# A change to a kernel

A Trainium2 kernel in raw Bass. Each change is traced through the code before it is run; then its result is given, and at the end why.

## The kernel

This version passes the check below. Parts that the changes do not touch are left out, as marked.

~~~python
from contextlib import ExitStack
import numpy as np
import concourse.bass as bass
from concourse import mybir
ALU = mybir.AluOpType
ACT = mybir.ActivationFunctionType
F32 = mybir.dt.float32
BF16 = mybir.dt.bfloat16
U32 = mybir.dt.uint32
I32 = mybir.dt.int32
AX_X = mybir.AxisListType.X
P = 128
D = 128
B, S = 2, 1024
NTOK = B * S
NT = NTOK // P
TPB = S // P
CH = 512
NCH = NTOK // CH
TPC = CH // P
NL = 4
LN_EPS = 1e-5
DI, DS, DTR, KC = 256, 16, 8, 4
ET = DI // P
FI, FB = 352, 16
FKT = [128, 128, 96]
XB, HB = D // FB, FI // FB
FP4_MAGIC = 1.5 * 2.0 ** 22
FP4_DOWN = 1.0 - 2.0 ** -22
NH, DH = 16, 8
L1_EPS = 1e-6
L2_SCALE = DH ** -0.5
NEG = -1.0e30
H3, D3, E3 = 8, 8, 16
LAMBDA_INIT = 0.8 - 0.6 * float(np.exp(-0.3 * 12))
L3_SCORE = float(D3) ** -0.25
L3_EPS = 1e-8
NE, FE = 8, 512
FT = FE // P
CAPACITY = 320
NBLK = (2 * NTOK + NE * (P - 1)) // P
NBUF, QBUF = 3, 6
LEAD = 1.3
NOWHERE = 1 << 20
ROUND = 1.5 * 2.0 ** 23
class Engine:
    def __init__(self, e, sem):
        self.e, self.sem, self.n, self.seen = e, sem, 0, {}
    def wait(self, *after):
        for mark in after:
            if mark is None:
                continue
            if isinstance(mark, list):
                self.wait(*mark)
                continue
            sem, value, key = mark
            if self.seen.get(key, 0) < value:
                self.e.wait_ge(sem, value)
                self.seen[key] = value
    def mark(self, ins):
        self.n += 1
        ins.then_inc(self.sem, 1)
        return (self.sem, self.n, id(self.sem))
def build_program(nc, A, out):
    with ExitStack() as top:
        _program(nc, A, out, top)
def _program(nc, A, out, top):
    def sem(name):
        return top.enter_context(nc.semaphore(name))
    def sb(name, shape, dt=F32, ctx=top):
        return ctx.enter_context(nc.sbuf_tensor("sb_" + name, shape, dt))
    PE = Engine(nc.tensor, sem("pe_done"))
    DV = Engine(nc.vector, sem("dve_done"))
    AC = Engine(nc.scalar, sem("act_done"))
    GP = Engine(nc.gpsimd, sem("pool_done"))
    SP = Engine(nc.sync, sem("sp_unused"))
    pe, dv, ac, gp, sp = nc.tensor, nc.vector, nc.scalar, nc.gpsimd, nc.sync
    def load(group_sem, pairs, eng=sp):
        for dst, src in pairs:
            eng.dma_start(dst, src).then_inc(group_sem, 16)
        return (group_sem, 16 * len(pairs), id(group_sem))
    def everyone():
        return [(E.sem, E.n, id(E.sem)) for E in (PE, DV, AC, GP)]
    ps = top.enter_context(nc.psum_tensor("ps", [P, 8, CH], F32))
    x = sb("x", [P, NT, D])
    hT = sb("hT", [P, NTOK])
    xn = sb("xn", [P, NT, D])
    ident = sb("ident", [P, P])
    modF = sb("modF", [P, NL, 4, B])
    gate = sb("gate", [P, NL, 2, B, D])
# ... lines 91 to 103 left out
    m_ident = load(sem("ld_ident"), [(ident[:], A["ident"])])
    marks = {}
# ... lines 106 to 108 left out
    for grp in ("mod", "l0", "f0", "l1", "l2", "f2", "l3"):
        names = [n for n in w if n.split("_")[1] == grp]
        marks[grp] = load(sem("ld_" + grp), [(w[n][:], A[n]) for n in names])
    fill = sem("fill")
    sp.dma_start(A["moe_y"].rearrange("(b p) r -> p b r", p=P),
                 A["c_f2_zero"].unsqueeze(1).to_broadcast([P, 2 * NT, D])).then_inc(fill, 16)
    m_fill = (fill, 16, id(fill))
    with mod_ctx as ctx:
        silb = sb("silb", [P, NL, B, P], ctx=ctx)
        gsign = sb("gsign", [P, NL, 2, B, D], ctx=ctx)
        AC.wait(marks["mod"])
        m = AC.mark(ac.activation(silc[:], w["c_mod_c"][:], ACT.Silu))
        DV.wait(m)
        m = DV.mark(dv.tensor_copy(silb[:], silc[:].unsqueeze(3).to_broadcast([P, NL, B, P])))
        PE.wait(m, marks["mod"])
        for l in range(NL):
            for j, part in enumerate((0, 1, 3, 4)):
# ... lines 126 to 129 left out
        rows = [(l, g, b, part) for l in range(NL) for g, part in ((0, 2), (1, 5)) for b in range(B)]
# ... lines 131 to 149 left out
        m_mod0 = DV.mark(dv.tensor_scalar(mod0[:, 1], mod0[:, 1], 1.0, None, ALU.add))
# ... lines 151 to 157 left out
        m_gate = DV.mark(dv.scalar_tensor_tensor(g_flat, s_flat, -1.0, g_flat, ALU.add, ALU.mult))
    m_half = GP.mark(gp.memset(half[:], -0.5))
    def fence():
        for E in (PE, DV, AC, GP, SP):
            E.wait(everyone())
    def normalise(m_x):
        DV.wait(m_x)
        for t in range(NT):
            m = DV.mark(dv.bn_stats(stats[:, t, :], x[:, t, :]))
        DV.wait(m, everyone())
        for t in range(NT):
            m = DV.mark(dv.bn_aggr(meanvar[:, t, :], stats[:, t, :]))
        GP.wait(m, m_half)
        m = GP.mark(gp.tensor_scalar(rstd[:], meanvar[:, :, 1], LN_EPS, None, ALU.add))
        GP.wait(m)
        m = GP.mark(gp.tensor_tensor(rstd[:], rstd[:], half[:], ALU.pow))
        DV.wait(m)
        out = []
        for t in range(NT):
            out.append(DV.mark(dv.tensor_scalar(xn[:, t, :], x[:, t, :], meanvar[:, t, 0:1], rstd[:, t:t + 1],
                                                ALU.subtract, ALU.mult)))
        return out
    def modulated(l, part, m_x):
        m_n = normalise(m_x)
        out = []
        for c in range(NCH):
            PE.wait(m_n[c * TPC + TPC - 1], m_ident)
            if c < 2:
                PE.wait(everyone())
            for t in range(TPC):
                i = pe.transpose(ps[:, c, t * P:(t + 1) * P], xn[:, c * TPC + t, :], ident[:])
            m = PE.mark(i)
            AC.wait(m, m_mod)
            b = c * CH // S
            out.append(AC.mark(ac.activation(hT[:, c * CH:(c + 1) * CH], ps[:, c, :], ACT.Identity,
                                             scale=modF[:, l, part * 2 + 1, b:b + 1],
                                             bias=modF[:, l, part * 2, b:b + 1])))
        return out
    def layer0_mixer(m_x, ctx):
        m_h = modulated(0, 0, m_x)
        wi, wx, wdt, wo = w["w_l0_in"], w["w_l0_x"], w["w_l0_dt"], w["w_l0_out"]
        vec, alog = w["w_l0_vec"], w["w_l0_alog"]
        xp = sb("xp", [P, ET, B, KC - 1 + S], ctx=ctx)
        gz = sb("gz", [P, ET, NTOK], ctx=ctx)
        u = sb("u", [P, ET, NTOK], ctx=ctx)
# ... lines 203 to 210 left out
        sel = sb("sel", [3 * 2 * DS, 2 * DS, P], BF16, ctx=ctx)
        DV.wait(marks["l0"], m_gate)
        m = DV.mark(dv.memset(xp[:, :, :, 0:KC - 1], 0.0))
        m_sel = DV.mark(dv.tensor_copy(sel[:], w["c_l0_sel"][:].unsqueeze(2).to_broadcast([96, 2 * DS, P])))
        for b in range(B):
            m_wog = DV.mark(dv.tensor_tensor(wog[:, b], wo[:], gate[:, 0, 0, b, :].unsqueeze(1).to_broadcast([P, ET, D]),
                                             ALU.mult))
        AC.wait(marks["l0"])
        m = AC.mark(ac.activation(negA[:], alog[:], ACT.Exp))
        DV.wait(m, m_ident)
        m_negA = DV.mark(dv.tensor_scalar(negA[:], negA[:], -1.0, None, ALU.mult))
        for et in range(ET):
            m_skip = DV.mark(dv.tensor_scalar(skip[:, et, :], ident[:], vec[:, et, 6:7], None, ALU.mult))
        free = [None] * 8
        m_xz = {}
        k = 0
        PE.wait(marks["l0"])
        for e in range(2 * ET):
            for c in range(NCH):
# ... lines 230 to 260 left out
        for c in range(NCH):
# ... lines 262 to 266 left out
                          start=e == 0, stop=e == ET - 1)
            for e in range(ET):
                t = pe.matmul(ps[32:64, 2 + bank, :], wx[:, e, DTR:DTR + 2 * DS], u[:, e, c * CH:(c + 1) * CH],
                              start=e == 0, stop=e == ET - 1)
            m = PE.mark(t)
            DV.wait(m)
            m_dtr = DV.mark(dv.tensor_scalar(dtr[:, c * CH:(c + 1) * CH], ps[0:DTR, bank, :], 0.0, 1.0,
                                             ALU.max, ALU.min))
            free[bank] = DV.mark(dv.tensor_copy(bcr[:, c * CH:(c + 1) * CH], ps[32:64, 2 + bank, :]))
            PE.wait(m_dtr)
            for e in range(ET):
                bank2 = 4 + 2 * (c % 2) + e
                PE.wait(free[bank2])
# ... lines 280 to 301 left out
        DV.wait(m)
        m_dtu = DV.mark(dv.tensor_tensor(dtu[:], dt[:], u[:], ALU.mult))
        SL = 4
        dA = sb("dA", [P, SL, CH], ctx=ctx)
        hs = sb("hs", [P, SL, CH], ctx=ctx)
        gs = sb("gs", [P, SL, CH], ctx=ctx)
        cs = sb("cs", [P, 2, S], ctx=ctx)
        NHF = S // CH
        NB_ = 3
        steps = [(b, n, e, hf) for b in range(B) for n in range(DS) for e in range(ET) for hf in range(NHF)]
        per_b = len(steps) // B
        m_b, m_dA, m_in, m_scan, m_gs, m_acc, m_cs = {}, {}, {}, {}, {}, {}, {}
        m_c = [free[3]]
        m_y0 = {}
        m_out = []
        def c_rows(k, hf):
            b, n = divmod(k, DS)
            PE.wait(m_sel, m_p, m_c[0])
            m = PE.mark(pe.matmul(ps[:, 3, :], sel[:, DS + n, :], bc3[:, b * S + hf * CH:b * S + (hf + 1) * CH],
                                  start=True, stop=True))
            AC.wait(m, m_gs.get((k - 1) * ET * NHF - 1))
            m_c[0] = m_cs[k, hf] = AC.mark(ac.activation(cs[:, k % 2, hf * CH:(hf + 1) * CH], ps[:, 3, :], ACT.Copy))
        def b_row(q):
            b, n, e, hf = steps[q]
            PE.wait(m_sel, m_p, m_scan.get(q - NB_), free[q % NB_])
            m_b[q] = PE.mark(pe.matmul(ps[:, q % NB_, :], sel[:, n, :], bc3[:, b * S + hf * CH:b * S + (hf + 1) * CH],
                                       start=True, stop=True))
        def decay(q):
            b, n, e, hf = steps[q]
            t0 = b * S + hf * CH
            AC.wait(m_dtu, m_negA, m_scan.get(q - SL))
            m_dA[q] = AC.mark(ac.activation(dA[:, q % SL, :], dt[:, e, t0:t0 + CH], ACT.Exp, scale=negA[:, e, n:n + 1]))
        def inputs_(q):
            b, n, e, hf = steps[q]
            t0 = b * S + hf * CH
            DV.wait(m_b[q], m_dtu)
            m_in[q] = DV.mark(dv.tensor_tensor(ps[:, q % NB_, :], dtu[:, e, t0:t0 + CH], ps[:, q % NB_, :], ALU.mult))
        def scan(q):
            b, n, e, hf = steps[q]
            DV.wait(m_in[q], m_dA[q], m_gs.get(q - SL), m_scan.get(q - 1) if hf else None)
            init = hs[:, (q - 1) % SL, CH - 1:CH] if hf else 0.0
            m_scan[q] = DV.mark(dv.tensor_tensor_scan(hs[:, q % SL, :], dA[:, q % SL, :], ps[:, q % NB_, :], init,
                                                      ALU.mult, ALU.add))
        def times_c(q):
            b, n, e, hf = steps[q]
            k = b * DS + n
            GP.wait(m_scan[q], m_cs[k, hf], m_acc.get(q - SL))
            m_gs[q] = GP.mark(gp.tensor_tensor(gs[:, q % SL, :], hs[:, q % SL, :], cs[:, k % 2, hf * CH:(hf + 1) * CH],
                                               ALU.mult))
        def accumulate(q):
            b, n, e, hf = steps[q]
            PE.wait(m_gs[q])
            m_acc[q] = PE.mark(pe.matmul(ps[:, 4 + e * NHF + hf, :], ident[:], gs[:, q % SL, :], start=False,
                                         stop=n == DS - 1))
        def y_start(b):
            PE.wait(m_skip, m_u[0, b], m_u[1, b], m_y0.get(b - 1), free[4], free[5], free[6], free[7])
            for e in range(ET):
                for hf in range(NHF):
                    t0 = b * S + hf * CH
                    pe.matmul(ps[:, 4 + e * NHF + hf, :], skip[:, e, :], u[:, e, t0:t0 + CH], start=True, stop=False)
        def y_take(b):
            for e in range(ET):
                DV.wait(m_acc[(b + 1) * per_b - 1])
                m_y0[b] = DV.mark(dv.tensor_scalar(
                    u[:, e, b * S:(b + 1) * S], ps[:, 4 + e * NHF:4 + (e + 1) * NHF, :].rearrange("p a n -> p (a n)"),
                    0.0, 1.0, ALU.max, ALU.min))
        def y_out(b):
            for e in range(ET):
                dst = u[:, e, b * S:(b + 1) * S]
                DV.wait(m_y0[b], m_gz)
                m = DV.mark(dv.tensor_tensor(dst, dst, gz[:, e, b * S:(b + 1) * S], ALU.mult))
                DV.wait(m)
                m_y = DV.mark(dv.tensor_scalar(dst, dst, 0.0, 1.0, ALU.max, ALU.min))
            for hf in range(NHF):
                PE.wait(m_y, m_wog, m_c[0])
                for t in range(TPC):
                    t0 = b * S + hf * CH + t * P
                    for e in range(ET):
                        i = pe.matmul(ps[:, 3, t * P:(t + 1) * P], u[:, e, t0:t0 + P], wog[:, b, e, :],
                                      start=e == 0, stop=e == ET - 1)
                m = PE.mark(i)
                xs = x[:, b * TPB + hf * TPC:b * TPB + (hf + 1) * TPC, :]
                DV.wait(m)
                m_c[0] = DV.mark(dv.tensor_tensor(xs, xs, ps[:, 3, :].rearrange("p (t d) -> p t d", t=TPC), ALU.add))
                m_out.append(m_c[0])
        NQ, LAG = len(steps), 3
# ... lines 388 to 409 left out
                    b = (q - LAG) // per_b
                    y_take(b)
                    if b + 1 < B:
                        y_start(b + 1)
                    y_out(b)
        return m_out
    def fp4(src, dst, rows, nb, tmp, small, m):
        n = nb * FB
        sc, rs = small[0:rows, 0, 0:nb], small[0:rows, 1, 0:nb]
        v, e = tmp[0:rows, 0, 0:n], tmp[0:rows, 1, 0:n]
        blk = lambda a: a.rearrange("p (k i) -> p k i", i=FB)
        wide = lambda a: a.unsqueeze(2).to_broadcast([rows, nb, FB])
        DV.wait(m)
        m = DV.mark(dv.tensor_reduce(sc, blk(src), AX_X, ALU.max, apply_absolute_value=True))
        DV.wait(m)
        m = DV.mark(dv.tensor_scalar(sc, sc, 1.0 / 6.0, 1e-12, ALU.mult, ALU.max))
        DV.wait(m)
        m = DV.mark(dv.reciprocal(rs, sc))
        DV.wait(m)
        m = DV.mark(dv.tensor_scalar(rs, rs, FP4_DOWN, None, ALU.mult))
        DV.wait(m)
        m = DV.mark(dv.tensor_tensor(blk(v), blk(src), wide(rs), ALU.mult))
        DV.wait(m)
        m = DV.mark(dv.tensor_scalar(e.bitcast(U32), v.bitcast(U32), 0x7F800000, None, ALU.bitwise_and))
        DV.wait(m)
        m = DV.mark(dv.tensor_scalar(e, e, 1.0, FP4_MAGIC, ALU.max, ALU.mult))
        DV.wait(m)
        m = DV.mark(dv.tensor_tensor(v, v, e, ALU.add))
        DV.wait(m)
        m = DV.mark(dv.tensor_tensor(v, v, e, ALU.subtract))
        DV.wait(m)
        return DV.mark(dv.tensor_tensor(blk(dst), blk(v), wide(sc), ALU.mult))
    def layer0_ffn(m_x, ctx):
        wgu, wdn = w["w_f0_gu"], w["w_f0_dn"]
        G = 4
        tmp = sb("f0_tmp", [P, 2, G * FI], ctx=ctx)
        small = sb("f0_small", [P, 2, G * HB], ctx=ctx)
        wq = sb("f0_wq", [P, 6, D], ctx=ctx)
        wguT = sb("f0_wguT", [P, 2, FI], ctx=ctx)
        wdq = sb("f0_wdq", [P, FI], ctx=ctx)
        wdT = sb("f0_wdT", [P, B, 3, D], ctx=ctx)
        hm = sb("f0_hm", [P, NT, D], ctx=ctx)
        xqT = sb("f0_xqT", [P, 2, P], ctx=ctx)
        sg = sb("f0_sg", [P, 2, FI], ctx=ctx)
        hh = sb("f0_hh", [P, 2, G, FI], ctx=ctx)
        hqT = sb("f0_hqT", [P, 2, 3, P], ctx=ctx)
        m_w = marks["f0"]
        for k in range(6):
            r = FKT[k % 3]
            m_w = fp4(wgu[0:r, k, :], wq[0:r, k, :], r, XB, tmp, small, m_w)
        PE.wait(everyone(), m_w, m_ident)
        for k in range(6):
            r = FKT[k % 3]
            i = pe.transpose(ps[:, k // 3, (k % 3) * P:(k % 3) * P + r], wq[0:r, k, :], ident[0:r, 0:r])
        m = PE.mark(i)
        DV.wait(m)
        m_gu = DV.mark(dv.tensor_copy(wguT[:], ps[:, 0:2, 0:FI]))
        m_w = fp4(wdn[:], wdq[:], P, HB, tmp, small, m_w)
        PE.wait(m_w)
        for k in range(3):
            i = pe.transpose(ps[0:FKT[k], 2, k * P:(k + 1) * P], wdq[:, k * P:k * P + FKT[k]], ident[:])
        m = PE.mark(i)
        DV.wait(m, m_gate)
        for b in range(B):
            for k in range(3):
                r = FKT[k]
                m_dn = DV.mark(dv.tensor_tensor(wdT[0:r, b, k, :], ps[0:r, 2, k * P:(k + 1) * P], gate[0:r, 0, 1, b, :],
                                                ALU.mult))
        m_n = normalise(m_x)
        m_q = []
        for g in range(NT // G):
            b = g * G // TPB
            hg = hm[:, g * G:(g + 1) * G, :]
            DV.wait(m_n[g * G + G - 1], m_mod0)
            bc = lambda k: mod0[:, k, b, :].unsqueeze(1).to_broadcast([P, G, D])
            m = DV.mark(dv.tensor_tensor(hg, xn[:, g * G:(g + 1) * G, :], bc(1), ALU.mult))
            DV.wait(m)
            m = DV.mark(dv.tensor_tensor(hg, hg, bc(0), ALU.add))
            flat = hg.rearrange("p t d -> p (t d)")
            m_q.append(fp4(flat, flat, P, G * XB, tmp, small, m))
        m_out = []
        free = {}
        m_xq, m_gu2, m_hh = {}, {}, {}
        for g in range(NT // G):
            for j in range(G):
                t = g * G + j
                PE.wait(m_q[g], m_xq.get(t - 1))
                m = PE.mark(pe.transpose(ps[:, 0, 0:P], hm[:, t, :], ident[:]))
                AC.wait(m, m_gu2.get(t - 2))
                m_xq[t] = AC.mark(ac.activation(xqT[:, t % 2, :], ps[:, 0, 0:P], ACT.Copy))
                PE.wait(m_xq[t], m_gu, m_hh.get(t - 1))
                pe.matmul(ps[:, 1, 0:FI], xqT[:, t % 2, :], wguT[:, 0, :], start=True, stop=True)
                m_gu2[t] = PE.mark(pe.matmul(ps[:, 2, 0:FI], xqT[:, t % 2, :], wguT[:, 1, :], start=True, stop=True))
                AC.wait(m_gu2[t], m_hh.get(t - 2))
                m = AC.mark(ac.activation(sg[:, t % 2, :], ps[:, 1, 0:FI], ACT.Silu))
                DV.wait(m, free.get(("hh", g - 2)))
                m_hh[t] = DV.mark(dv.tensor_tensor(hh[:, g % 2, j, :], sg[:, t % 2, :], ps[:, 2, 0:FI], ALU.mult))
            hf = hh[:, g % 2].rearrange("p t n -> p (t n)")
            m_hq = fp4(hf, hf, P, G * HB, tmp, small, m_hh[g * G + G - 1])
            PE.wait(free.get("down"))
            for j in range(G):
                t = g * G + j
                PE.wait(m_hq, free.get(("tp", t - 1)))
                for k in range(3):
                    i = pe.transpose(ps[0:FKT[k], 3, k * P:(k + 1) * P], hh[:, g % 2, j, k * P:k * P + FKT[k]], ident[:])
                m = PE.mark(i)
                free["hh", g] = m
                AC.wait(m, free.get(("dn", t - 2)))
                AC.mark(ac.activation(hqT[:, t % 2, 0:2, :], ps[:, 3, 0:2 * P].rearrange("p (k n) -> p k n", k=2), ACT.Copy))
                m = AC.mark(ac.activation(hqT[0:FKT[2], t % 2, 2, :], ps[0:FKT[2], 3, 2 * P:3 * P], ACT.Copy))
                free["tp", t] = m
                PE.wait(m, m_dn)
                for k in range(3):
                    i = pe.matmul(ps[:, 4, j * P:(j + 1) * P], hqT[0:FKT[k], t % 2, k, :],
                                  wdT[0:FKT[k], t // TPB, k, :], start=k == 0, stop=k == 2)
                free["dn", t] = m = PE.mark(i)
            xs = x[:, g * G:(g + 1) * G, :]
            DV.wait(m)
            free["down"] = DV.mark(dv.tensor_tensor(xs, xs, ps[:, 4, :].rearrange("p (t d) -> p t d", t=G), ALU.add))
            m_out.append(free["down"])
        return m_out
    def layer1_mixer(m_x, ctx):
        m_h = modulated(1, 0, m_x)
        wq, wkv, wo = w["w_l1_q"], w["w_l1_kv"], w["w_l1_o"]
        brow, bq = w["w_l1_rows"], w["w_l1_bq"]
        decc, decr, blk = w["c_l1_decc"], w["c_l1_decr"], w["c_l1_blk"]
# ... lines 536 to 545 left out
        eps = sb("l1_eps", [P, 1], ctx=ctx)
        DV.wait(marks["l1"], m_gate)
        m_1 = [DV.mark(dv.memset(ones[:], 1.0)), DV.mark(dv.memset(v[:, :, D:D + 1], 1.0)),
               DV.mark(dv.memset(eps[:], L1_EPS))]
# ... lines 550 to 553 left out
        for c in range(NCH):
            PE.wait(m_h[c], marks["l1"], everyone() if c == 0 else None)
            m = PE.mark(pe.matmul(ps[:, 4 + c, :], wq[:], hT[:, c * CH:(c + 1) * CH], start=True, stop=True))
            AC.wait(m, marks["l1"])
            m = AC.mark(ac.activation(qf[:, c * CH:(c + 1) * CH], ps[:, 4 + c, :], ACT.Relu, bias=bq[:, 0:1]))
            GP.wait(m, marks["l1"])
            o = c * CH % S
            m_qf.append(GP.mark(gp.tensor_tensor(qf[:, c * CH:(c + 1) * CH], qf[:, c * CH:(c + 1) * CH],
                                                 decr[:, o:o + CH], ALU.mult)))
        free = {}
        m_kv = {}
        for t in range(NT):
            bank = t % 4
            PE.wait(free.get(bank), m_1)
            pe.matmul(ps[:, bank, 0:2 * D], hT[:, t * P:(t + 1) * P], wkv[:], start=True, stop=False)
            m = PE.mark(pe.matmul(ps[:, bank, 0:2 * D], ones[:], brow[0:1, 0:2 * D], start=False, stop=True))
# ... lines 570 to 601 left out
        m_out = []
        for c in range(NCH):
            b = c * CH // S
            PE.wait(m_o[c], m_w, m)
            for j in range(TPC):
                t = c * TPC + j
# ... lines 608 to 614 left out
    def layer1_ffn(m_x, ctx):
# ... lines 616 to 619 left out
        th = sb("l1_th", [P, NT, D], ctx=ctx)
        PE.wait(everyone())
        m = PE.mark(pe.matmul(ps[:, 4, 0:D], wf[:, 1, :], wf[:, 0, :], start=True, stop=True))
        DV.wait(m)
# ... lines 624 to 628 left out
        m_w = DV.mark(dv.tensor_copy(w123[:], ps[:, 4, 0:D]))
        m_h = modulated(1, 1, m_x)
        m_out = []
        for c in range(NCH):
            b = c * CH // S
            PE.wait(m_h[c], m_w, m_1)
            for j in range(TPC):
                t = c * TPC + j
# ... lines 637 to 647 left out
    def layer2_mixer(m_x, ctx):
# ... lines 649 to 652 left out
        R = 9 * DH
        HG = 4
# ... lines 655 to 661 left out
        VR = DH + 1
# ... lines 663 to 679 left out
        free = {}
# ... lines 681 to 697 left out
        def split(u, i):
            c, j = units[u]
            cs_ = slice(c * CH, (c + 1) * CH)
            AC.wait(m_raw[u])
            m_p[j, c] = m = AC.mark(ac.activation(parts[:, j, i, cs_], raw[j][:, cs_], ACT.Copy))
            if i < 2:
                E_, e_ = (GP, gp) if j == 0 else (DV, dv)
                E_.wait(m)
                m_raw[u] = E_.mark(e_.tensor_tensor(raw[j][:, cs_], raw[j][:, cs_], parts[:, j, i, cs_], ALU.subtract))
# ... lines 707 to 722 left out
        NSET = B * NH // HG
# ... lines 724 to 726 left out
        def spill_parts(b):
            SP.wait([m_p[j, c] for j in range(2) for c in range(b * 2, b * 2 + 2)])
            for j in range(2):
                for d in range(3):
                    sp.dma_start(spill[j, :, d, :, b * S:(b + 1) * S], parts[:, j, d, b * S:(b + 1) * S]).then_inc(sp_sem[b], 16)
            m_spill[b] = (sp_sem[b], 96, id(sp_sem[b]))
# ... lines 733 to 813 left out
                def products(e, kt, width):
                    PE.wait(m_ex[e], bank_free[ob])
                    for g in range(HG):
                        v0 = ((b * TPB + kt) * NH + h0 + g) * VR
                        tt = pe.matmul(ps[32 * g:32 * g + 32, ob, CH - width:CH], v[:, v0:v0 + 32],
                                       pT[:, e % 2, g, 0:width], start=kt == 0, stop=kt == n_kt - 1,
                                       skip_group_check=True)
                    m_pv[e] = PE.mark(tt)
# ... lines 822 to 851 left out
                def back(m_copy=m_copy, ob=ob, t0=b * TPB + qc * TPC, h0=h0):
                    PE.wait(m_copy)
                    for t in range(TPC):
                        tt = pe.transpose(ps[:, ob, t * P:(t + 1) * P], oT[:, 0, t * P:(t + 1) * P], ident[:])
                    m_oT[0] = m = PE.mark(tt)
                    DV.wait(m)
                    src = ps[:, ob, :].rearrange("p (t g r) -> p t g r", t=TPC, g=HG)[:, :, :, 0:DH + 1]
                    bank_free[ob] = DV.mark(dv.tensor_copy(o[:, t0:t0 + TPC, h0:h0 + HG, :], src))
                to_tokens.append(back)
            m_s2[s] = m_pv[e]
        MAX_COST = HG * (sum((t + 1) * P for t in range(TPB)) + 100 * (TPB + TPB // 2))
        OUT_COST = sum(4 * ((qc + 1) * CH - max(qc * CH, kt * P)) for qc in range(S // CH) for kt in range((qc + 1) * TPC))
# ... lines 864 to 899 left out
        return project(m, m_w, wog, x_of=None)
    def project(m_on, m_w, wog, x_of=None):
# ... lines 902 to 919 left out
    def layer3_mixer(m_x, ctx):
        m_h = modulated(3, 0, m_x)
        wqkv, wo, vec, lamv, rope = w["w_l3_qkv"], w["w_l3_o"], w["w_l3_vec"], w["w_l3_lam"], w["c_l3_rope"]
        NQ = 2 * H3
# ... lines 924 to 927 left out
        sc = sb("l3_sc", [P, NT, 2, H3, H3], ctx=ctx)
# ... lines 929 to 934 left out
        hf = sb("l3_hf", [P, NT * H3], ctx=ctx)
# ... lines 936 to 949 left out
        free = {}
# ... lines 951 to 982 left out
        wide = stf.unsqueeze(2).to_broadcast([P, NT * 2 * H3, H3])
# ... lines 984 to 1044 left out
        wide = lambda a_: a_.unsqueeze(2).to_broadcast([P, NT, NE])
# ... lines 1046 to 1073 left out
        m_w = DV.mark(dv.tensor_tensor(top8[:, :, 0:2], top8[:, :, 0:2], s1[:].unsqueeze(2).to_broadcast([P, NT, 2]),
                                       ALU.mult))
# ... lines 1076 to 1084 left out
        blk = sb(tag + "_blk", [P, 4, NE], ctx=ctx)
# ... lines 1086 to 1098 left out
        flat = ohb[:].rearrange("p k t e -> p (k t e)")
# ... lines 1100 to 1153 left out
    def slot_tables(ctx, tag, slot, m_slot, top8, m_w, at_off):
        blk = sb(tag + "_sblk", [P, 2, NT], ctx=ctx)
# ... lines 1156 to 1160 left out
        tmp = sb(tag + "_tmp", [P, NBLK], ctx=ctx)
# ... lines 1162 to 1173 left out
        HT = NT // 2
# ... lines 1175 to 1209 left out
    def experts(m_x, ctx, l, tag, gw, w_in, w_up, w_out, func, capacity, m_weights):
        m_h = modulated(l, 1, m_x)
        h_rows, ysum = A["moe_h"], A["moe_y"]
        rows = sb(tag + "_rows", [P, 2, NT, D], ctx=ctx)
# ... lines 1214 to 1218 left out
        oh, top8, m_oh, m_w = softmax_top2(gw, ctx, tag, m_h)
# ... lines 1220 to 1231 left out
        tok, row, wt, m_tok, m_row, m_wt = slot_tables(ctx, tag, slot, m_slot, top8, m_w,
                                                              (rows[:, 1], xn))
        GP.wait(m_tok, m_row, m_fill, (put, 16 * NCH, id(put)))
        PE.wait(m_weights, m_owner, everyone())
        AC.wait(everyone())
        DV.wait(everyone())
        s_in = [sem(f"{tag}_in{j}") for j in range(QBUF)]
        s_out = [sem(f"{tag}_out{j}") for j in range(NBUF)]
        s_tr, s_x, s_up, s_act, s_gated, s_ht, s_hc, s_dn, s_y = (
            sem(f"{tag}_{n}") for n in ("tr", "x", "up", "act", "gated", "ht", "hc", "dn", "y"))
        def past(e, sem_, i, k, back=0):
            if not isinstance(i, int) or k - back >= 0:
                e.wait_ge(sem_, i * QBUF + (k - back + 1))
        def past_dma(e, sems, i, k, back=0):
            if not isinstance(i, int) or k - back >= 0:
                n = len(sems)
                e.wait_ge(sems[(k - back) % n], (i * (QBUF // n) + ((k - back) // n + 1)) * 16)
        def fetch(k):
            past(gp, s_tr, 0, k, QBUF)
            gp.indirect_dma_start(in_q[:, k % QBUF, :], None, h_rows,
                                  bass.IndirectOffsetOnAxis(ap=tok[:, k:k + 1], axis=0)).then_inc(s_in[k % QBUF], 16)
        def transpose_in(i, k):
            past_dma(pe, s_in, i, k)
            past(pe, s_x, i, k, 1)
            pe.transpose(ps[:, 6, 0:P], in_q[:, k % QBUF, 0:D], ident[:]).then_inc(s_tr, 1)
        def copy_in(i, k):
            past(ac, s_tr, i, k)
            past(ac, s_up, i, k, NBUF)
            ac.activation(xT[:, k % NBUF, :], ps[:, 6, 0:P], ACT.Copy).then_inc(s_x, 1)
        def up(i, k):
            e = pe.value_load(owner[0:1, bass.ds(i * QBUF + k, 1)], min_val=0, max_val=NE - 1)
            past(pe, s_x, i, k)
            past(pe, s_gated, i, k, 2)
            bank = 2 * (k % 2)
            m = pe.matmul(ps[:, bank, :], xT[:, k % NBUF, :], w_in[:, bass.ds(e, 1), :], start=True, stop=True)
            if w_up is not None:
                m = pe.matmul(ps[:, bank + 1, :], xT[:, k % NBUF, :], w_up[:, bass.ds(e, 1), :], start=True, stop=True)
            m.then_inc(s_up, 1)
        def act(i, k):
            past(ac, s_up, i, k)
            past(ac, s_ht, i, k, NBUF)
            ac.activation(hid[:, k % NBUF, :], ps[:, 2 * (k % 2), :], func).then_inc(s_act if w_up is not None else s_gated, 1)
        def gated(i, k):
            past(dv, s_act, i, k)
            dv.tensor_tensor(hid[:, k % NBUF, :], hid[:, k % NBUF, :], ps[:, 2 * (k % 2) + 1, :],
                             ALU.mult).then_inc(s_gated, 1)
        def transpose_hid(i, k):
            past(pe, s_gated, i, k)
            past(pe, s_hc, i, k, 1)
            for f in range(FT):
                m = pe.transpose(ps[:, 4, f * P:(f + 1) * P], hid[:, k % NBUF, f * P:(f + 1) * P], ident[:])
            m.then_inc(s_ht, 1)
        def copy_hid(i, k):
            e, eng = (ac, AC) if w_up is not None else (dv, DV)
            past(e, s_ht, i, k)
            past(e, s_dn, i, k, NBUF)
            if w_up is not None:
                m = ac.activation(hidT[:, k % NBUF, :], ps[:, 4, :], ACT.Copy)
            else:
                m = dv.tensor_copy(hidT[:, k % NBUF, :], ps[:, 4, :])
            m.then_inc(s_hc, 1)
        def down(i, k):
            e = pe.value_load(owner[0:1, bass.ds(i * QBUF + k, 1)], min_val=0, max_val=NE - 1)
            past(pe, s_hc, i, k)
            past(pe, s_y, i, k, 1)
            for f in range(FT):
                m = pe.matmul(ps[:, 7, 0:D], hidT[:, k % NBUF, f * P:(f + 1) * P],
                              w_out[:, bass.ds(e, 1), f, :], start=f == 0, stop=f == FT - 1)
            m.then_inc(s_dn, 1)
        def weigh(i, k):
            past(dv, s_dn, i, k)
            past_dma(dv, s_out, i, k, NBUF)
            dv.tensor_scalar(yb[:, k % NBUF, :], ps[:, 7, 0:D], wt[:, bass.ds(i * QBUF + k, 1)], None,
                             ALU.mult).then_inc(s_y, 1)
        def scatter(k):
            past(gp, s_y, 0, k)
            gp.indirect_dma_start(ysum, bass.IndirectOffsetOnAxis(ap=row[:, k:k + 1], axis=0),
                                  yb[:, k % NBUF, :], None, bounds_check=2 * NTOK - 1, oob_is_err=False
                                  ).then_inc(s_out[k % NBUF], 16)
        def blocks(e, parts):
            leads = [lead for _, lead in parts]
            first, last = QBUF, NBLK - max(leads)
            turns = (last - first) // QBUF
            def step(i, s):
                for part, lead in parts:
                    if not isinstance(i, int) or 0 <= s + lead < NBLK:
                        part(i, s + lead)
# ... lines 1319 to 1356 left out
    def layer2_ffn(m_x, ctx):
        return experts(m_x, ctx, 2, "f2", w["w_f2_gw"], w["w_f2_in"], w["w_f2_up"], w["w_f2_out"], ACT.Silu, CAPACITY,
                       [marks["f2i"], marks["f2o"]])
    def layer3_ffn(m_x, ctx):
        return experts(m_x, ctx, 3, "f3", w["w_l3_gw"], w["w_f3_in"], None, w["w_f3_out"], ACT.Gelu, None, marks["f3"])
    fence()
    m = m_x
    stages = [layer0_mixer, layer0_ffn, layer1_mixer, layer1_ffn, layer2_mixer, layer2_ffn, layer3_mixer, layer3_ffn]
    last_ctx = ExitStack()
    for i, stage in enumerate(stages[:STAGES]):
        for at, grp, names in ((1, "f2i", ("w_f2_in", "w_f2_up")), (5, "f2c", ("c_f2_iota", "c_f2_ids", "c_f2_block")), (5, "f2o", ("w_f2_out",)),
                               (5, "f3", ("w_f3_in", "w_f3_out"))):
            if i == at:
                for name in names:
                    w[name] = sb("s" + name, list(A[name].shape), ctx=last_ctx)
                marks[grp] = load(sem("ld_" + grp), [(w[n][:], A[n]) for n in names])
        with ExitStack() as ctx:
            m = stage(m, ctx)
        fence()
    st = sem("store")
    SP.wait(m, list(marks.values()))
    sp.dma_start(out.rearrange("(t p) d -> p t d", p=P), x[:]).then_inc(st, 16)
    sp.wait_ge(st, 16)
    last_ctx.close()
STAGES = 8
def laid_out(inp):
    f = np.float32
    bf = mybir.dt.np(BF16)
    T = lambda a: np.ascontiguousarray(np.asarray(a).T)
# ... lines 1386 to 1400 left out
    out["c_l0_sel"] = np.tile(np.eye(2 * DS), (3, 1)).astype(bf)
    out["c_l0_iota"] = np.tile(np.arange(NE, dtype=f), (P, 1))
# ... lines 1403 to 1416 left out
    out["c_l1_decr"] = np.tile(dec, (P, 1))
# ... lines 1418 to 1420 left out
    wq, wk, wv = np.split(inp["L2_attn_w_qkv"], 3, 1)
# ... lines 1422 to 1428 left out
    out["c_l2_rope"] = np.ascontiguousarray(np.stack([np.tile(np.concatenate([cos, cos]), (NH, 1)),
                                                      np.tile(np.concatenate([-sin, sin]), (NH, 1))], 1))
# ... lines 1431 to 1442 left out
    out["c_f2_iota"] = np.tile(np.arange(P, dtype=f), (P, 1))
    out["c_f2_zero"] = np.zeros((P, D), f)
    W = {n: inp["L3_attn_" + n] for n in ("Wq", "Wk", "Wv")}
# ... lines 1446 to 1448 left out
    out["w_l3_vec"] = np.tile(np.stack([inp["L3_attn_ln_w"], inp["L3_attn_ln_b"]])[None], (P, 1, 1))
    out["w_l3_lam"] = np.tile(np.stack([np.stack([inp["L3_attn_lambda_q1"], inp["L3_attn_lambda_q2"]]),
# ... lines 1451 to 1453 left out
    sign = np.tile(np.array([-1.0, 1.0], f), D3 // 2)
# ... lines 1455 to 1460 left out
def scratch(nc, A):
    for name, shape, dt in (("spill", (2, NH, 3, DH, NTOK), BF16), ("moe_h", (NTOK, D), F32),
                            ("moe_y", (2 * NTOK, D), F32)):
        A[name] = nc.dram_tensor(name, shape, dt, kind="Internal").ap()
def kernel(**inputs):
    import concourse.bacc as bacc
    from concourse.bass_utils import run_bass_kernel_spmd
    arrays = {n: np.ascontiguousarray(a) for n, a in laid_out({k: np.asarray(v) for k, v in inputs.items()}).items()}
    nc = bacc.Bacc("TRN2", target_bir_lowering=False, num_devices=1)
    A = {n: nc.dram_tensor(n, a.shape, mybir.dt.from_np(a.dtype), kind="ExternalInput").ap() for n, a in arrays.items()}
    scratch(nc, A)
    out = nc.dram_tensor("out", (NTOK, D), F32, kind="ExternalOutput").ap()
    build_program(nc, A, out)
    r = run_bass_kernel_spmd(nc, [arrays], core_ids=[0])
    return r.results[0]["out"].reshape(B, S, D)
~~~

## The check

Each version is built for the chip and then run in the instruction-level simulator with its race detector on. The run must end, and the outputs must be finite and agree with the reference within bounds. A version can fail by a data race, a semaphore race, a deadlock, NaN or inf, wrong values, a read of memory that it has not written, or a refusal by the build. The simulator fills memory that was never written with NaN and refuses most reads of bytes that still belong to an earlier tile.

## Change 1, to the kernel above

~~~diff
--- before.py
+++ after.py
@@ -193,6 +193,67 @@
                                              scale=modF[:, l, part * 2 + 1, b:b + 1],
                                              bias=modF[:, l, part * 2, b:b + 1])))
         return out
+    scratch_free = {}
+    def fp4_steps(src, dst, rows, nb, tmp, small, m):
+        n = nb * FB
+        sc, rs = small[0:rows, 0, 0:nb], small[0:rows, 1, 0:nb]
+        v, e = tmp[0:rows, 0, 0:n], tmp[0:rows, 1, 0:n]
+        blk = lambda a: a.rearrange("p (k i) -> p k i", i=FB)
+        wide = lambda a: a.unsqueeze(2).to_broadcast([rows, nb, FB])
+        steps = (
+            lambda: dv.tensor_reduce(sc, blk(src), AX_X, ALU.max, apply_absolute_value=True),
+            lambda: dv.tensor_scalar(sc, sc, 1.0 / 6.0, 1e-12, ALU.mult, ALU.max),
+            lambda: dv.reciprocal(rs, sc),
+            lambda: dv.tensor_scalar(rs, rs, FP4_DOWN, None, ALU.mult),
+            lambda: dv.tensor_tensor(blk(v), blk(src), wide(rs), ALU.mult),
+            lambda: dv.tensor_scalar(e.bitcast(U32), v.bitcast(U32), 0x7F800000, None, ALU.bitwise_and),
+            lambda: dv.tensor_scalar(e, e, 1.0, FP4_MAGIC, ALU.max, ALU.mult),
+            lambda: dv.tensor_tensor(v, v, e, ALU.add),
+            lambda: dv.tensor_tensor(v, v, e, ALU.subtract),
+            lambda: dv.tensor_tensor(blk(dst), blk(v), wide(sc), ALU.mult))
+        DV.wait(scratch_free.get(tmp.name))
+        for step in steps:
+            DV.wait(m)
+            m = scratch_free[tmp.name] = DV.mark(step())
+            yield m
+    def ffn0_weights(ctx):
+        wgu, wdn = w["w_f0_gu"], w["w_f0_dn"]
+        tmp = sb("f0w_tmp", [P, 2, FI], ctx=ctx)
+        small = sb("f0w_small", [P, 2, HB], ctx=ctx)
+        wq, wdq = wgu, wdn
+        got = {"guT": sb("f0_wguT", [P, 2, FI], ctx=ctx), "dT": sb("f0_wdT", [P, B, 3, D], ctx=ctx)}
+        def steps():
+            m_w = marks["f0"]
+            for k in range(6):
+                r = FKT[k % 3]
+                for m_w in fp4_steps(wgu[0:r, k, :], wq[0:r, k, :], r, XB, tmp, small, m_w):
+                    yield
+            got["m_q"] = m_w
+            for m_w in fp4_steps(wdn[:], wdq[:], P, HB, tmp, small, m_w):
+                yield
+            got["m_dq"] = m_w
+        got["steps"] = steps()
+        def transposed():
+            for _ in got["steps"]:
+                pass
+            PE.wait(everyone(), got["m_q"], got["m_dq"], m_ident)
+            for k in range(6):
+                r = FKT[k % 3]
+                i = pe.transpose(ps[:, 5 + k // 3, (k % 3) * P:(k % 3) * P + r], wq[0:r, k, :], ident[0:r, 0:r])
+            m = PE.mark(i)
+            DV.wait(m)
+            got["m_gu"] = DV.mark(dv.tensor_copy(got["guT"][:], ps[:, 5:7, 0:FI]))
+            for k in range(3):
+                i = pe.transpose(ps[0:FKT[k], 7, k * P:(k + 1) * P], wdq[:, k * P:k * P + FKT[k]], ident[:])
+            m = PE.mark(i)
+            DV.wait(m, m_gate)
+            for b in range(B):
+                for k in range(3):
+                    r = FKT[k]
+                    got["m_dn"] = DV.mark(dv.tensor_tensor(got["dT"][0:r, b, k, :], ps[0:r, 7, k * P:(k + 1) * P],
+                                                           gate[0:r, 0, 1, b, :], ALU.mult))
+        got["transposed"] = transposed
+        return got
     def layer0_mixer(m_x, ctx):
         m_h = modulated(0, 0, m_x)
         wi, wx, wdt, wo = w["w_l0_in"], w["w_l0_x"], w["w_l0_dt"], w["w_l0_out"]
@@ -270,6 +331,8 @@
                               start=e == 0, stop=e == ET - 1)
             m = PE.mark(t)
             DV.wait(m)
+            for _ in range(18):
+                next(f0w["steps"], None)
             m_dtr = DV.mark(dv.tensor_scalar(dtr[:, c * CH:(c + 1) * CH], ps[0:DTR, bank, :], 0.0, 1.0,
                                              ALU.max, ALU.min))
             free[bank] = DV.mark(dv.tensor_copy(bcr[:, c * CH:(c + 1) * CH], ps[32:64, 2 + bank, :]))
@@ -305,7 +368,7 @@
         dA = sb("dA", [P, SL, CH], ctx=ctx)
         hs = sb("hs", [P, SL, CH], ctx=ctx)
         gs = sb("gs", [P, SL, CH], ctx=ctx)
-        cs = sb("cs", [P, 2, S], ctx=ctx)
+        cs = xp[:].rearrange("p e b n -> p (e b n)")[:, 0:2 * S].rearrange("p (z n) -> p z n", z=2)
         NHF = S // CH
         NB_ = 3
         steps = [(b, n, e, hf) for b in range(B) for n in range(DS) for e in range(ET) for hf in range(NHF)]
@@ -413,120 +476,108 @@
                         y_start(b + 1)
                     y_out(b)
         return m_out
-    def fp4(src, dst, rows, nb, tmp, small, m):
-        n = nb * FB
-        sc, rs = small[0:rows, 0, 0:nb], small[0:rows, 1, 0:nb]
-        v, e = tmp[0:rows, 0, 0:n], tmp[0:rows, 1, 0:n]
-        blk = lambda a: a.rearrange("p (k i) -> p k i", i=FB)
-        wide = lambda a: a.unsqueeze(2).to_broadcast([rows, nb, FB])
-        DV.wait(m)
-        m = DV.mark(dv.tensor_reduce(sc, blk(src), AX_X, ALU.max, apply_absolute_value=True))
-        DV.wait(m)
-        m = DV.mark(dv.tensor_scalar(sc, sc, 1.0 / 6.0, 1e-12, ALU.mult, ALU.max))
-        DV.wait(m)
-        m = DV.mark(dv.reciprocal(rs, sc))
-        DV.wait(m)
-        m = DV.mark(dv.tensor_scalar(rs, rs, FP4_DOWN, None, ALU.mult))
-        DV.wait(m)
-        m = DV.mark(dv.tensor_tensor(blk(v), blk(src), wide(rs), ALU.mult))
-        DV.wait(m)
-        m = DV.mark(dv.tensor_scalar(e.bitcast(U32), v.bitcast(U32), 0x7F800000, None, ALU.bitwise_and))
-        DV.wait(m)
-        m = DV.mark(dv.tensor_scalar(e, e, 1.0, FP4_MAGIC, ALU.max, ALU.mult))
-        DV.wait(m)
-        m = DV.mark(dv.tensor_tensor(v, v, e, ALU.add))
-        DV.wait(m)
-        m = DV.mark(dv.tensor_tensor(v, v, e, ALU.subtract))
-        DV.wait(m)
-        return DV.mark(dv.tensor_tensor(blk(dst), blk(v), wide(sc), ALU.mult))
     def layer0_ffn(m_x, ctx):
-        wgu, wdn = w["w_f0_gu"], w["w_f0_dn"]
         G = 4
         tmp = sb("f0_tmp", [P, 2, G * FI], ctx=ctx)
         small = sb("f0_small", [P, 2, G * HB], ctx=ctx)
-        wq = sb("f0_wq", [P, 6, D], ctx=ctx)
-        wguT = sb("f0_wguT", [P, 2, FI], ctx=ctx)
-        wdq = sb("f0_wdq", [P, FI], ctx=ctx)
-        wdT = sb("f0_wdT", [P, B, 3, D], ctx=ctx)
+        wguT, wdT = f0w["guT"], f0w["dT"]
         hm = sb("f0_hm", [P, NT, D], ctx=ctx)
         xqT = sb("f0_xqT", [P, 2, P], ctx=ctx)
         sg = sb("f0_sg", [P, 2, FI], ctx=ctx)
         hh = sb("f0_hh", [P, 2, G, FI], ctx=ctx)
         hqT = sb("f0_hqT", [P, 2, 3, P], ctx=ctx)
-        m_w = marks["f0"]
-        for k in range(6):
-            r = FKT[k % 3]
-            m_w = fp4(wgu[0:r, k, :], wq[0:r, k, :], r, XB, tmp, small, m_w)
-        PE.wait(everyone(), m_w, m_ident)
-        for k in range(6):
-            r = FKT[k % 3]
-            i = pe.transpose(ps[:, k // 3, (k % 3) * P:(k % 3) * P + r], wq[0:r, k, :], ident[0:r, 0:r])
-        m = PE.mark(i)
-        DV.wait(m)
-        m_gu = DV.mark(dv.tensor_copy(wguT[:], ps[:, 0:2, 0:FI]))
-        m_w = fp4(wdn[:], wdq[:], P, HB, tmp, small, m_w)
-        PE.wait(m_w)
-        for k in range(3):
-            i = pe.transpose(ps[0:FKT[k], 2, k * P:(k + 1) * P], wdq[:, k * P:k * P + FKT[k]], ident[:])
-        m = PE.mark(i)
-        DV.wait(m, m_gate)
-        for b in range(B):
-            for k in range(3):
-                r = FKT[k]
-                m_dn = DV.mark(dv.tensor_tensor(wdT[0:r, b, k, :], ps[0:r, 2, k * P:(k + 1) * P], gate[0:r, 0, 1, b, :],
-                                                ALU.mult))
+        NG = NT // G
         m_n = normalise(m_x)
-        m_q = []
-        for g in range(NT // G):
+        f0w["transposed"]()
+        m_gu, m_dn = f0w["m_gu"], f0w["m_dn"]
+        m_out = []
+        free = {}
+        m_hm, m_q, m_xq, m_gu2, m_hh = {}, {}, {}, {}, {}
+        def modulate(g):
             b = g * G // TPB
             hg = hm[:, g * G:(g + 1) * G, :]
-            DV.wait(m_n[g * G + G - 1], m_mod0)
             bc = lambda k: mod0[:, k, b, :].unsqueeze(1).to_broadcast([P, G, D])
-            m = DV.mark(dv.tensor_tensor(hg, xn[:, g * G:(g + 1) * G, :], bc(1), ALU.mult))
-            DV.wait(m)
-            m = DV.mark(dv.tensor_tensor(hg, hg, bc(0), ALU.add))
-            flat = hg.rearrange("p t d -> p (t d)")
-            m_q.append(fp4(flat, flat, P, G * XB, tmp, small, m))
-        m_out = []
-        free = {}
-        m_xq, m_gu2, m_hh = {}, {}, {}
-        for g in range(NT // G):
+            E_, e_ = (DV, dv) if g == 0 else (GP, gp)
+            E_.wait(m_n[g * G + G - 1], m_mod0)
+            m = E_.mark(e_.tensor_tensor(hg, xn[:, g * G:(g + 1) * G, :], bc(1), ALU.mult))
+            E_.wait(m)
+            m_hm[g] = E_.mark(e_.tensor_tensor(hg, hg, bc(0), ALU.add))
+        def quantise_h(g):
+            flat = hm[:, g * G:(g + 1) * G, :].rearrange("p t d -> p (t d)")
+            for m_q[g] in fp4_steps(flat, flat, P, G * XB, tmp, small, m_hm[g]):
+                yield
+        def gate_up(g):
             for j in range(G):
                 t = g * G + j
+                z = t % 2
                 PE.wait(m_q[g], m_xq.get(t - 1))
                 m = PE.mark(pe.transpose(ps[:, 0, 0:P], hm[:, t, :], ident[:]))
                 AC.wait(m, m_gu2.get(t - 2))
-                m_xq[t] = AC.mark(ac.activation(xqT[:, t % 2, :], ps[:, 0, 0:P], ACT.Copy))
-                PE.wait(m_xq[t], m_gu, m_hh.get(t - 1))
-                pe.matmul(ps[:, 1, 0:FI], xqT[:, t % 2, :], wguT[:, 0, :], start=True, stop=True)
-                m_gu2[t] = PE.mark(pe.matmul(ps[:, 2, 0:FI], xqT[:, t % 2, :], wguT[:, 1, :], start=True, stop=True))
+                m_xq[t] = AC.mark(ac.activation(xqT[:, z, :], ps[:, 0, 0:P], ACT.Copy))
+                PE.wait(m_xq[t], m_gu, m_hh.get(t - 2))
+                pe.matmul(ps[:, 1 + 2 * z, 0:FI], xqT[:, z, :], wguT[:, 0, :], start=True, stop=True)
+                m_gu2[t] = PE.mark(pe.matmul(ps[:, 2 + 2 * z, 0:FI], xqT[:, z, :], wguT[:, 1, :], start=True, stop=True))
                 AC.wait(m_gu2[t], m_hh.get(t - 2))
-                m = AC.mark(ac.activation(sg[:, t % 2, :], ps[:, 1, 0:FI], ACT.Silu))
+                m = AC.mark(ac.activation(sg[:, z, :], ps[:, 1 + 2 * z, 0:FI], ACT.Silu))
                 DV.wait(m, free.get(("hh", g - 2)))
-                m_hh[t] = DV.mark(dv.tensor_tensor(hh[:, g % 2, j, :], sg[:, t % 2, :], ps[:, 2, 0:FI], ALU.mult))
-            hf = hh[:, g % 2].rearrange("p t n -> p (t n)")
-            m_hq = fp4(hf, hf, P, G * HB, tmp, small, m_hh[g * G + G - 1])
-            PE.wait(free.get("down"))
+                m_hh[t] = DV.mark(dv.tensor_tensor(hh[:, g % 2, j, :], sg[:, z, :], ps[:, 2 + 2 * z, 0:FI], ALU.mult))
+                yield
+        def down(g, m_hq):
+            PE.wait(free.get(("down", g - 2)))
+            bank = 6 + g % 2
             for j in range(G):
                 t = g * G + j
                 PE.wait(m_hq, free.get(("tp", t - 1)))
                 for k in range(3):
-                    i = pe.transpose(ps[0:FKT[k], 3, k * P:(k + 1) * P], hh[:, g % 2, j, k * P:k * P + FKT[k]], ident[:])
+                    i = pe.transpose(ps[0:FKT[k], 5, k * P:(k + 1) * P], hh[:, g % 2, j, k * P:k * P + FKT[k]], ident[:])
                 m = PE.mark(i)
                 free["hh", g] = m
                 AC.wait(m, free.get(("dn", t - 2)))
-                AC.mark(ac.activation(hqT[:, t % 2, 0:2, :], ps[:, 3, 0:2 * P].rearrange("p (k n) -> p k n", k=2), ACT.Copy))
-                m = AC.mark(ac.activation(hqT[0:FKT[2], t % 2, 2, :], ps[0:FKT[2], 3, 2 * P:3 * P], ACT.Copy))
+                AC.mark(ac.activation(hqT[:, t % 2, 0:2, :], ps[:, 5, 0:2 * P].rearrange("p (k n) -> p k n", k=2), ACT.Copy))
+                m = AC.mark(ac.activation(hqT[0:FKT[2], t % 2, 2, :], ps[0:FKT[2], 5, 2 * P:3 * P], ACT.Copy))
                 free["tp", t] = m
                 PE.wait(m, m_dn)
                 for k in range(3):
-                    i = pe.matmul(ps[:, 4, j * P:(j + 1) * P], hqT[0:FKT[k], t % 2, k, :],
+                    i = pe.matmul(ps[:, bank, j * P:(j + 1) * P], hqT[0:FKT[k], t % 2, k, :],
                                   wdT[0:FKT[k], t // TPB, k, :], start=k == 0, stop=k == 2)
-                free["dn", t] = m = PE.mark(i)
+                free["dn", t] = i = PE.mark(i)
+                yield
             xs = x[:, g * G:(g + 1) * G, :]
-            DV.wait(m)
-            free["down"] = DV.mark(dv.tensor_tensor(xs, xs, ps[:, 4, :].rearrange("p (t d) -> p t d", t=G), ALU.add))
-            m_out.append(free["down"])
+            DV.wait(i)
+            free["down", g] = DV.mark(dv.tensor_tensor(xs, xs, ps[:, bank, :].rearrange("p (t d) -> p t d", t=G), ALU.add))
+            m_out.append(free["down", g])
+            yield
+        for g in range(NG):
+            modulate(g)
+        for _ in quantise_h(0):
+            pass
+        for _ in gate_up(0):
+            pass
+        for _ in quantise_h(1):
+            pass
+        for g in range(NG + 1):
+            others = [gate_up(g + 1)] if g + 1 < NG else []
+            if g > 0:
+                others.append(down(g - 1, m_hq))
+            if g < NG:
+                hf = hh[:, g % 2].rearrange("p t n -> p (t n)")
+                done = [m_hh[g * G + G - 1]]
+                for n, m in enumerate(fp4_steps(hf, hf, P, G * HB, tmp, small, done[0])):
+                    m_new = m
+                    if n >= 3:
+                        for o_ in others:
+                            next(o_, None)
+                for o_ in others:
+                    for _ in o_:
+                        pass
+                m_hq = m_new
+                if g + 2 < NG:
+                    for _ in quantise_h(g + 2):
+                        pass
+            else:
+                for o_ in others:
+                    for _ in o_:
+                        pass
         return m_out
     def layer1_mixer(m_x, ctx):
         m_h = modulated(1, 0, m_x)
@@ -1363,8 +1414,10 @@
     m = m_x
     stages = [layer0_mixer, layer0_ffn, layer1_mixer, layer1_ffn, layer2_mixer, layer2_ffn, layer3_mixer, layer3_ffn]
     last_ctx = ExitStack()
+    f0_ctx = ExitStack()
+    f0w = ffn0_weights(f0_ctx)
     for i, stage in enumerate(stages[:STAGES]):
-        for at, grp, names in ((1, "f2i", ("w_f2_in", "w_f2_up")), (5, "f2c", ("c_f2_iota", "c_f2_ids", "c_f2_block")), (5, "f2o", ("w_f2_out",)),
+        for at, grp, names in ((2, "f2i", ("w_f2_in", "w_f2_up")), (5, "f2c", ("c_f2_iota", "c_f2_ids", "c_f2_block")), (5, "f2o", ("w_f2_out",)),
                                (5, "f3", ("w_f3_in", "w_f3_out"))):
             if i == at:
                 for name in names:
@@ -1373,6 +1426,8 @@
         with ExitStack() as ctx:
             m = stage(m, ctx)
         fence()
+        if i == min(1, STAGES - 1):
+            f0_ctx.close()
     st = sem("store")
     SP.wait(m, list(marks.values()))
     sp.dma_start(out.rearrange("(t p) d -> p t d", p=P), x[:]).then_inc(st, 16)
~~~

### Trace

1. The hunks, in order.
 - `fp4_steps` replaces `fp4` as a generator; it uses `tmp`, `small` and the new dict `scratch_free`.
 - `ffn0_weights` allocates `f0w_tmp`, `f0w_small`, `f0_wguT` and `f0_wdT`, quantises `wgu` and `wdn` in place, and transposes through banks 5, 6, 7.
 - `layer0_mixer` takes 18 weight steps per chunk, and `cs` becomes a view of `xp`.
 - `layer0_ffn` is split into `modulate` (GP for g > 0), `quantise_h`, `gate_up` (banks 0 to 4, parity z) and `down` (bank 5, then 6 or 7), and interleaved.
 - The `f2i` load moves from stage 1 to stage 2; `f0_ctx` closes after stage 1.

2. `fp4_steps`. Each step does `DV.wait(m)` on the previous mark, so the ten instructions form a completion chain. Across calls, `DV.wait(scratch_free.get(tmp.name))` waits for the last user of the same scratch before `sc` is rewritten. With dst = src, `src` is read in steps 1 and 5 and written in step 10. The chain orders these, so the in-place form holds.

3. Weight steps. Six calls of 10 plus one of 10 give 70 steps. The mixer takes 18 × 4 = 72, and `next(..., None)` absorbs the two extra. The first step waits on `marks["f0"]`. The widest n is 22 × 16 = 352, equal to FI in `f0w_tmp`. The instructions sit between `DV.wait(m)` and the `m_dtr` instruction, and touch no PSUM. `f0w` is assigned before any stage is called, so the name exists.

4. `cs` over `xp`. `xp` holds 2 × 2 × 1027 = 4108 words per partition; the view needs 2048. Question: can the ACT write of `cs` meet a convolution read of `xp`? The first `cs` write waits for a PE matmul, which waits for `m_p`, the parts of `bc3`. Those come from `bcr`, made from matmuls on `u`, the convolution's result. The convolution and `bc3` lines (230 to 260, 280 to 301) are left out, so this rests on the visible data chain, which does order all chunks if `m_p` is the last part. No fault is shown.

5. Space. In stage 0, `cs` gives back 8192 bytes. The additions are 2816 + 176 + 2816 + 3072 = 8880 bytes, a growth of 688. The total has left-out parts and cannot be formed. Stage 1 loses the two f2 weight tensors of 16 KiB each, and `wq`, `wdq`. `f0_ctx` closes before `last_ctx` enters anything at stage 2, so the nesting is kept.

6. `transposed()`. `PE.wait(everyone(), ...)` precedes the writes of banks 5 and 6. DV copies `ps[:, 5:7, 0:FI]`, columns 0 to 351, all written by 128 + 128 + 96. PE then fills bank 7 while DV reads 5 and 6: different banks. `down` meets banks 5 to 7 only after PE has waited `m_gu` and, before bank 6 or 7, `m_dn`. This closes.

7. `modulate` on GP. It reads `xn` after `m_n[g*4+3]` and `mod0` after `m_mod0`; everything is in SBUF, which the Trainium skill requires for GpSimd. The add waits for the multiply, and `quantise_h` waits `m_hm[g]`. The bytes of `hm` were fenced at the stage boundary. No hazard.

8. `gate_up` banks. For t = 2, z = 0: banks 1 and 2 were last read by the Silu and multiply of t = 0. `PE.wait(..., m_hh.get(t - 2))` covers the multiply, which itself waited for the Silu. Bank 0 is covered by `m_xq(t-1)`, `xqT` by `m_gu2(t-2)` and `sg` by `m_hh(t-2)`. The two-deep rotation is sound.

9. `hh` has two slots, `g % 2`. The writer in `gate_up` does `DV.wait(m, free.get(("hh", g - 2)))`, then writes `hh[:, g % 2, j, :]`. The reader is `down`, which transposes `hh[:, g % 2, j, ...]` on PE and afterwards records `free["hh", g] = m`. Question: is the mark recorded before the writer looks it up?
 - Main loop g = 0: `others = [gate_up(1)]`, writing slot 1; quantisation works on slot 0. Clean.
 - Main loop g = 1: `others = [gate_up(2), down(0, m_hq)]`. Both use slot 0. At n = 3 the first `next` runs `gate_up(2)` with j = 0, t = 8. It looks up `("hh", 0)`, which is absent, because `down(0)` has not begun. The wait receives None, and DV writes `hh[:, 0, 0, :]` after only the Silu of t = 8.
 - The second `next` runs `down(0)` with j = 0. PE waits for `m_hq`, the end of the slot 0 quantisation in the previous turn, and transposes `hh[:, 0, 0, :]`. `tp` of t = -1 is None.

10. Search for another order between those two accesses. On PE the transposes follow the t = 8 gate matmuls. The DV write needs those matmuls and the Silu, but nothing from the transposes. The transposes wait neither for `m_hh[8]` nor for anything later on DV. The write and the read of the same 352 words per partition are therefore unordered. If the transposes go first, group 0 is still right; if DV goes first, token tile 0's hidden values are replaced by tile 8's unquantised ones.

11. The middle trip, n = 4: `gate_up(2)` with j = 1 now finds `free["hh", 0]`, but it is the mark of `down(0)`'s j = 0 transposes. It writes `hh[:, 0, 1, :]`, which `down(0)` reads only on its next step. The same one-step lag holds for j = 2 and 3. Main loop g = 2 repeats it in slot 1 with `gate_up(3)` and `down(1)`. At g = 3 and g = 4 only `down` remains, so no overwrite follows.

12. Remaining places. `hqT` reuse waits `("dn", t - 2)`, bank 5 waits `("tp", t - 1)`, and banks 6 and 7 wait `("down", g - 2)`, each recorded by an earlier finished `down`. `tmp` is never shared by two running quantisations, since `quantise_h` runs alone. None of these waits points forward, so no deadlock appears.

13. Weighing. The unordered pair in `hh` exists on every schedule, since the missing wait is fixed at build time. Wrong values depend on which engine arrives first, so they rank below it. The `xp` view and the space are lesser doubts on unseen lines. The forecast is that the race detector reports the DV write of `hh` against the PE transpose of `down(0)`.

Verdict before the run: it fails with a data race (chance of passing: 4 in 100).

### Result

The version failed with a data race.

~~~text
RaceCondition: Single-core race (core 0)
WRITE(sb_f0_hh) without proper synchronization with prior op READ(sb_f0_hh) which is PE instruction #489, but this WRITE is only synchronized with PE instructions through #488.
Prior Instruction I-3292 :  PE Matmult out=[dt.float32@ps_set+2560:[[4096, 128], [1, 128]]] in=[dt.float32@sb_ident_set:[[128, 128], [1, 128]], dt.float32@sb_f0_hh_set:[[2816, 128], [1, 128]]] start_tensor_calc=True stop_tensor_calc=True is_transpose=True tile_size=(128, 128) tile_position=(0, 0) 
Current Instruction I-3291 : DVE TensorTensor wait:S[act_done]>=224 out=[dt.float32@sb_f0_hh_set:[[2816, 128], [1, 352]]] in=[dt.float32@sb_f0_sg_set:[[704, 128], [1, 352]], dt.float32@ps_set+1024:[[4096, 128], [1, 352]]] op=AluOpType.mult  update:S[dve_done]++1
Prior Instruction Traceback:
  File 
~~~

## Trying a fix

Steps 9 to 11 found this: the WRITE of `sb_f0_hh` is `gate_up(2)` at t = 8, ordered through PE #488; the READ, #489, is the `down(0)` transpose into word 2560, bank 5. Repair: step `down` first, so each `free["hh", g]` exists before its lookup.

~~~diff
--- before.py
+++ after.py
@@ -557,7 +557,7 @@
             pass
         for g in range(NG + 1):
-            others = [gate_up(g + 1)] if g + 1 < NG else []
-            if g > 0:
-                others.append(down(g - 1, m_hq))
+            others = [down(g - 1, m_hq)] if g > 0 else []
+            if g + 1 < NG:
+                others.append(gate_up(g + 1))
             if g < NG:
                 hf = hh[:, g % 2].rearrange("p t n -> p (t n)")
~~~

Each step of `down` now records its transposes of tile j before `gate_up` overwrites tile j of that slot, so the multiply waits for exactly those reads, in both slots. Every wait still names work issued earlier, so no cycle appears; seven interleaved calls cover the five steps of each generator, and no space is added. The remaining risk lies after this point: the move of the `f2i` load and values not yet compared. That weighs little. Chance of passing: 90 in 100.

The patched version passed the check.

The run confirms that stepping `down` first closes the race, and the bounds were met; the patched version was not run on a chip. The patch cures the fault by swapping the two generators' turns: each multiply now waits for the transposes of its own tile, as slot reuse needs, and the generators are still interleaved. One slip in the forecast: "five steps of each generator" fits `down`; `gate_up` yields four times, over `range(G)`.

## Why change 1 failed

The rule comes from the code: an overwrite on another engine must be ordered after the read, here by a wait on the reader's mark or on a mark that follows it. Where the order rests on the reader's mark, the mark for that tile must exist when the wait is written, since `Engine.wait` skips None and an earlier tile's mark does not cover a later read. Before the change, each group's transposes were all recorded before a later group looked them up.

A chip is exposed too. The Trainium skill's architecture overview says engines run in parallel and unsynchronised access to the same memory is a real hazard. Wrong values there were not run.

The trace in hindsight. Steps 9 and 10 decided it. One clause of step 12 is false: it says that each of those marks is recorded by an earlier finished `down`. That holds for `("down", g - 2)`, but `("tp", t - 1)` for `j` > 0 and `("dn", t - 2)` for `j` > 1 are recorded by earlier steps of the same running `down`. They still exist before they are looked up, so the step's conclusion stands. Step 4 rested on the left-out convolution and `bc3` lines. Step 5 rested on unprinted shapes for its 16 KiB weights and on an unformed total; its 8880 and 688 recount correctly. The patched version leaves the `cs` view and the allocations alone, so its pass settles both for this check. The later overlaps of step 11, `j` = 1 to 3 and `gate_up(3)` with `down(1)`, are not named by the message; the same change of order removes them, because `down` re-records `free["hh", g]` for each tile just before `gate_up` looks it up for the same `j`.

To carry over. When sequential code is split into generators stepped in turn, check each dictionary of marks: where nothing else orders two accesses, the step that records the first one's mark must run before the step that looks it up, for the same tile. A `.get` that returns None becomes no wait at all, which is right only where there is no earlier access to wait for or where something else orders the two accesses.
